# A change to a kernel

A Trainium2 kernel in raw Bass. Each change is traced through the code before it is run; then its result is given, and at the end why.

## The inputs

From the reference program:

~~~python
kernel_name = 'mk_flamingo_gated_d4_seqx_r8_1aeb56'
~~~

The reference program's inputs, by name, type and shape:

~~~text
x: float32 [8, 256, 128]
ctx_1024: float32 [8, 256, 128]
mask_SxS2_ik0: int32 [256, 256]
mask_BxS2_ik0: int32 [8, 256]
g_xattn: float32 [4]
g_ffn: float32 [4]
L0_xattn_Wq: float32 [128, 128]
L0_xattn_Wk: float32 [128, 128]
L0_xattn_Wv: float32 [128, 128]
L0_xattn_Wo: float32 [128, 128]
L0_xattn_q_norm_w: float32 [8]
L0_xattn_k_norm_w: float32 [8]
L0_ffn_Wqkv: float32 [6, 128, 3072]
L0_ffn_q_scale: float32 [6, 64]
L0_ffn_k_scale: float32 [6, 64]
L0_ffn_Wo: float32 [6, 1024, 128]
L0_ffn_ln_g: float32 [6, 128]
L0_ffn_ln_b: float32 [6, 128]
L0_ffn_W1: float32 [6, 128, 682]
L0_ffn_b1: float32 [6, 682]
L0_ffn_W2: float32 [6, 341, 128]
L0_ffn_b2: float32 [6, 128]
L1_xattn_Wq: float32 [128, 128]
L1_xattn_bq: float32 [128]
L1_xattn_Wk: float32 [128, 128]
L1_xattn_bk: float32 [128]
L1_xattn_Wv: float32 [128, 128]
L1_xattn_bv: float32 [128]
L1_xattn_Wo: float32 [128, 128]
L1_xattn_bo: float32 [128]
L1_ffn_Wr: float32 [128, 8]
L1_ffn_br: float32 [8]
L1_ffn_W1: float32 [8, 128, 128]
L1_ffn_b1: float32 [8, 128]
L1_ffn_W2: float32 [8, 128, 128]
L1_ffn_b2: float32 [8, 128]
L2_xattn_Wq: float32 [128, 128]
L2_xattn_Wk: float32 [128, 128]
L2_xattn_Wv: float32 [128, 128]
L2_xattn_Wo: float32 [128, 128]
L2_ffn_gate_w: float32 [8, 128]
L2_ffn_gate_b: float32 [8]
L2_ffn_expert_w: float32 [8, 128, 128]
L2_ffn_expert_b: float32 [8, 128]
L3_xattn_wq: float32 [128, 128]
L3_xattn_bq: float32 [128]
L3_xattn_wk: float32 [128, 128]
L3_xattn_bk: float32 [128]
L3_xattn_wv: float32 [128, 128]
L3_xattn_bv: float32 [128]
L3_xattn_wo: float32 [128, 128]
L3_xattn_bo: float32 [128]
L3_ffn_weight: float32 [128, 128]
L3_ffn_ln_gamma: float32 [128]
L3_ffn_ln_beta: float32 [128]
~~~

## The kernel

This version passes the check below. Parts that the changes do not touch are left out, as marked.

~~~python
from contextlib import ExitStack
import numpy as np
import concourse.bass as bass
from concourse import mybir
F32 = mybir.dt.float32
F32R = mybir.dt.float32r
BF16 = mybir.dt.bfloat16
I32 = mybir.dt.int32
ALU = mybir.AluOpType
ACT = mybir.ActivationFunctionType
AX = mybir.AxisListType
P = 128
NB, SEQ = 8, 256
# ... lines 14 to 16 left out
DEPTH, LHD, WIN = 6, 64, 32
INNER = HEADS * LHD
FFN_IN = int(P * 4 * 2 / 3)
FFC = -(-FFN_IN // P)
EXPERTS = 8
RSPAN = LHD + WIN
MASKED = -(2.0 ** 100)
C = 512
# ... lines 25 to 116 left out
class Core:
    def __init__(self, nc, ctx, a):
# ... lines 119 to 133 left out
        self.st = ctx.enter_context(nc.psum_tensor("st", [P, 4, C], F32))
        self.ov = ctx.enter_context(nc.psum_tensor("ov", [P, C], F32))
# ... lines 136 to 189 left out
def layernorm(g, use, src, out, eps, tmp, scale=None, shift=None):
# ... lines 191 to 196 left out
    with nc.Block() as block:
# ... lines 198 to 223 left out
        def _(dve):
            for c in range(4):
                dve.wait_ge(rstd, 2 * (base + c) + 2)
                dve.tensor_tensor(out(c), g.st[:, c, :], rs[:, c, :], ALU.mult).then_inc(normed, 1)
                if scale is not None:
# ... lines 229 to 372 left out
def cross_attention(g, l, q_all, k_all, mask2, tmp):
# ... lines 374 to 378 left out
    values_summed, out_ready = g.sem("x_values_summed"), g.sem("x_out_ready")
# ... lines 380 to 405 left out
    with nc.Block() as block:
        @block.tensor
        def _(pe):
# ... lines 409 to 419 left out
            def values(b):
                bank = take_bank(f"V{b}")
                for t in range(2):
                    at = b * SEQ + t * P
                    mm = pe.matmul(bank[:, t * P:(t + 1) * P], g.ctxT[:, at:at + P], g.wm(f"v{l}"), start=True, stop=True)
                mm.then_inc(ring_filled, 1)
# ... lines 426 to 441 left out
            def add_rows(r):
# ... lines 443 to 446 left out
                for x in range(2):
                    mm = pe.matmul(bank[:, x * SEQ:(x + 1) * SEQ], qmr[b % 2][rows, 2 * p + x, t * P:(t + 1) * P],
                                   ktr[rows, b * SEQ:(b + 1) * SEQ], start=l not in (1, 2), stop=True,
                                   skip_group_check=True)
                mm.then_inc(ring_filled, 1)
            def turn_maxima(b):
                bank = take_bank(f"T{b}")
                pe.wait_ge(max_twice, first + b + 1)
                for t in range(2):
                    mm = pe.transpose(bank[:, t * P:(t + 1) * P], mrow[b % 2][:, t, :, :].rearrange("p j i -> p (j i)"),
                                      g.f("ident"))
                mm.then_inc(ring_filled, 1)
# ... lines 459 to 471 left out
            def subtract_maxima(b, n):
# ... lines 473 to 476 left out
                for x in range(2):
                    sel = B_AT["selq"] + (2 * p + x) * P
                    mm = pe.matmul(st[:, j, x * SEQ:(x + 1) * SEQ], g.cb[rows, sel:sel + P], mt[b % 2][rows, :],
                                   start=False, stop=True, skip_group_check=True)
                mm.then_inc(scores_ready, 1)
            def run_of_scores(b, items):
                items = [(i[0], int(i[1:]) if i[0] == "S" else row_item(b, i)) for i in items]
                items = [(kind, n) for kind, n in items if kind == "S" or n < 16 * NB]
                for part in ([items] if l == 1 else [[i] for i in items]):
                    for kind, n in part:
# ... lines 487 to 490 left out
                    for kind, n in part:
# ... lines 492 to 495 left out
                    for kind, n in part:
                        if kind == "S":
                            subtract_maxima(b, n)
            def sum_values(b, quarter):
                i, sums, kc = quarter // 4, quarter // 2 % 2, quarter % 2
                p = i // 2
                if quarter % 8 == 0:
                    pe.wait_ge(probs_ready, 16 * (first + b) + 8 * (p + 1))
                if quarter == 0:
                    pe.wait_ge(v_staged, first + b + 1)
                    if b:
                        pe.wait_ge(out_ready, first + b)
                for c in range(4):
                    lhs = (g.cf[:, F_AT["sumpad"] + 32 * i:F_AT["sumpad"] + 32 * i + 32] if sums
                           else vpad[b % 2][:, kc, c * 160 + 32 * i:c * 160 + 32 * i + 32])
                    mm = pe.matmul(ov[32 * c:32 * c + 32, sums * SEQ:(sums + 1) * SEQ], lhs,
                                   pt[:, 8 * p + 4 * kc + c, i % 2 * SEQ:(i % 2 + 1) * SEQ],
                                   start=quarter == 0, stop=i == 3 and kc == 1, skip_group_check=True)
                mm.then_inc(values_summed, 1)
# ... lines 515 to 532 left out
            for b in range(NB):
                for run in runs_of(period):
# ... lines 535 to 537 left out
                    if kind == "Q":
                        sum_values(b, n)
                    if kind == "q" and b:
                        sum_values(b - 1, n)
# ... lines 542 to 547 left out
            for n in (int(item[1:]) for item in period if item[0] == "q"):
                sum_values(NB - 1, n)
            project_back(NB - 1)
        @block.scalar
        def _(act):
            act.preload_act_table_set(EXP_AND_LN)
            def stage_values(b):
# ... lines 555 to 557 left out
                else:
                    act.wait_ge(values_summed, 16 * (first + b - 1))
# ... lines 560 to 565 left out
            def probabilities(b, n):
                item = 16 * (first + b) + n
                act.wait_ge(scores_ready, item + 1)
                if b and n % 8 == 0:
                    act.wait_ge(values_summed, 16 * (first + b - 1) + n + 8)
# ... lines 571 to 606 left out
        def _(dve):
# ... lines 608 to 626 left out
            def normalise(b):
                dve.wait_ge(values_summed, 16 * (first + b + 1))
# ... lines 629 to 666 left out
GROUPS = 4
BATCHES = DEPTH * NB
STEPS = GROUPS * BATCHES
LAYER = GROUPS * NB
GQ = INNER // GROUPS
# ... lines 672 to 678 left out
def local_layers(g, t):
# ... lines 680 to 687 left out
    p_turned, p_copied = g.sem("l_probs_turned"), g.sem("l_probs_copied")
    values_gathered = g.sem("l_values_gathered")
    values_summed, values_out = g.sem("l_values_summed"), g.sem("l_values_out")
# ... lines 691 to 701 left out
    def chunk_at(N, lag):
        q, at = divmod(N - 2 * GROUPS + 1 - lag, 2 * GROUPS)
        return q if at == 0 and 0 <= q < BATCHES // 2 else None
# ... lines 705 to 712 left out
    with nc.Block() as block:
        @block.sync
        def _(sp):
            sp.dma_start(t.wf[:, :], g.a["wf"][:, cols(0, D_ALL - D_W1)]).then_inc(wf_loaded, 16)
            for N in range(STEPS):
# ... lines 718 to 731 left out
                    sp.dma_start(t.wf[:, :], g.a["wf"][:, cols(d, D_ALL - D_W1)]).then_inc(wf_loaded, 16)
        @block.tensor
        def _(pe):
            def project(N, j):
                d, k = N // LAYER, N % GROUPS
                wa = t.wa[d % 2]
                if j == 0 and N % LAYER == 0:
                    pe.wait_ge(w_loaded, d * 32 + 32)
                if j == 0 and k == 0:
                    pe.wait_ge(shifted, N // GROUPS + 1)
                if j == 0 and chunk_at(N - 3, 7) is not None:
                    pe.wait_ge(gated, FFC * chunk_at(N - 3, 7) + 2)
                if j == 1 and N >= 1:
                    pe.wait_ge(ring_act, 3 * N)
                if j == 2 and 1 <= N < AHEAD:
                    pe.wait_ge(ring_act, 3 * N - 1)
                if j == 2 and N >= AHEAD:
                    pe.wait_ge(exps_done, 2 * (N - AHEAD) + 1)
                out = bank(g, ("P0", "P1", "V")[j], N)
                if j < 2:
                    mm = pe.matmul(out, t.xs[:, j * P:(j + 1) * P], wa[:, k * C:(k + 1) * C], start=True, stop=True)
                else:
                    at = 2 * INNER + k * GQ
                    for tile in range(2):
                        mm = pe.matmul(out[:, tile * GQ:(tile + 1) * GQ], t.xs[:, tile * P:(tile + 1) * P],
                                       wa[:, at:at + GQ], start=True, stop=True, skip_group_check=True)
                mm.then_inc(filled, 1)
            def turn(N, k):
                for x in range(2):
                    pe.wait_ge(qk_normed, 2 * N + x + 1)
                    if x == 0 and k >= 1:
                        pe.wait_ge(exps_done, 2 * N)
                    if x == 1 and k + AHEAD - 1 < STEPS:
                        pe.wait_ge(ring_act, 3 * (N + AHEAD - 1) + 1)
                    out = bank(g, "QK"[x], k)
                    for cc in range(2):
                        at = k % GROUPS * C + x * GQ + cc * P
                        for tile in range(2):
                            mm = pe.transpose(out[:, cc * SEQ + tile * P:cc * SEQ + (tile + 1) * P], t.qk[:, tile, at:at + P], g.f("ident"))
                    mm.then_inc(turned, 1)
            def rows(N, k):
                out = [bank(g, f"R{hh}", k) for hh in range(2)]
                for hh in range(2):
                    for w in range(2):
                        band = B_AT["negband"] + w * SEQ
                        pe.matmul(out[hh][lane[w], :].rearrange("p (c k) -> p c k", c=2),
                                  g.cb[lane[hh], B_AT["ident"] + hh * LHD:B_AT["ident"] + (hh + 1) * LHD],
                                  g.cb[lane[hh], band:band + SEQ].unsqueeze(1).broadcast_to([LHD, 2, SEQ]),
                                  start=True, stop=False, skip_group_check=True)
                for c in range(2):
                    for q0, w, at, k0, n in ((0, 0, 0, 0, LHD), (LHD, 1, WIN, WIN, RSPAN),
                                             (P, 0, P, P, LHD), (P + LHD, 1, P + WIN, P + WIN, RSPAN),
                                             (P, 0, P + RSPAN, RSPAN, WIN)):
                        for hh in range(2):
                            mm = pe.matmul(out[hh][lane[w], c * SEQ + at:c * SEQ + at + n],
                                           t.qt[lane[hh], c, q0:q0 + LHD], t.kt[lane[hh], c, k0:k0 + n],
                                           start=False, stop=True, skip_group_check=True)
                mm.then_inc(rows_ready, 1)
            def turn_probs(N, k):
                pe.wait_ge(p_normed, 2 * N + 2)
                if chunk_at(N, 7) is not None:
                    pe.wait_ge(gated, FFC * chunk_at(N, 7) + 3)
                for tile in range(2):
                    if tile == 1:
                        ffn_bank_read(N)
                    for x in range(4):
                        c, hh = divmod(x, 2)
                        mm = pe.transpose(bank(g, f"T{tile}", k)[:, x * P:(x + 1) * P],
                                          t.pr[:, k % 2, hh, c, tile, :], g.f("ident"))
                    mm.then_inc(p_turned, 1)
            def ffn_bank_read(N):
                if chunk_at(N, 4) is not None:
                    pe.wait_ge(center_copied, chunk_at(N, 4) + 1)
                if chunk_at(N, 5) is not None:
                    pe.wait_ge(rstd, 2 * chunk_at(N, 5) + 1)
                if chunk_at(N, 8) is not None:
                    pe.wait_ge(updated, chunk_at(N, 8) + 1)
            def wait_for_rows(N, k):
                if k + AHEAD < STEPS:
                    pe.wait_ge(ring_act, 3 * (N + AHEAD) + 2)
# ... lines 812 to 838 stand in the diff
                pe.wait_ge(values_out, N + 1)
                if at == 0 and N:
                    pe.wait_ge(y_added, N // GROUPS)
                for c in range(2):
                    wo = D_WO + (2 * at + c) * P
                    mm = pe.matmul(g.sm[:, 0:SEQ], wa[:, wo:wo + P], t.o[:, c, :],
                                   start=at == c == 0, stop=at == GROUPS - 1 and c == 1, skip_group_check=True)
                mm.then_inc(out_filled, 1)
            def center(N, q):
                pe.wait_ge(f_shifted, 2 * q + 2)
                pe.matmul(ffn_bank(N), g.f("center"), t.fs[:, :], start=True, stop=True).then_inc(centered, 1)
            def mean_square(N, q):
                pe.wait_ge(squared, q + 1)
                pe.matmul(ffn_bank(N), g.f("mean"), t.fsq[:, :], start=True, stop=True).then_inc(variance, 1)
            def pairs(N, q):
                pe.wait_ge(normed, q + 1)
                for i in range(FFC):
                    if i == 1 and N + AHEAD < STEPS:
                        pe.wait_ge(ring_act, 3 * (N + AHEAD) + 3)
                    for x in range(2):
                        mm = pe.matmul(pair_banks(N, i)[x], t.wf[:, (x * FFC + i) * P:(x * FFC + i + 1) * P], t.xn[:, :],
                                       start=True, stop=True)
                    mm.then_inc(pair_filled, 1)
            def down(N, q):
                pe.wait_ge(gated, FFC * q + FFC)
                for i in range(FFC):
                    w2 = D_W2 - D_W1 + i * P
                    mm = pe.matmul(ffn_bank(N), t.wf[:, w2:w2 + P], t.h[:, i, :], start=i == 0, stop=i == FFC - 1)
                mm.then_inc(sum_filled, 1)
            def feed_forward(N):
                for lag, work in ((4, center), (5, mean_square), (7, pairs), (8, down)):
                    if chunk_at(N, lag) is not None:
                        work(N, chunk_at(N, lag))
            def step(N):
                if N + AHEAD < STEPS:
                    project(N + AHEAD, 0)
                    project(N + AHEAD, 1)
                if 1 <= N <= STEPS:
# ... lines 877 to 889 stand in the diff
                if N == 1:
# ... lines 891 to 899 stand in the diff
        def _(act):
            act.preload_act_table_set(EXP_AND_LN)
            def exps(N, k, hh):
                u = k % 2
                act.wait_ge(mins_ready, 2 * N + hh + 1)
                for x in range(4):
                    c, tile = divmod(x, 2)
                    kw = {"accum_out": t.ps[:, u, hh, x:x + 1]} if hh == 0 else {}
                    ins = act.activation(t.pr[:, u, hh, c, tile, :],
                                         bank(g, f"R{hh}", k)[:, x * P:(x + 1) * P], ACT.Exp, scale=-1.0,
                                         bias=t.mn[:, u, hh, x:x + 1], **kw)
                ins.then_inc(exps_done, 1)
            def squares(N, k, j):
                act.wait_ge(ring_dve, 2 * N + j + 1)
                if k >= 1:
                    act.wait_ge(sq_reduced, 2 * N + j - 1)
                act.activation(t.sq[:, j, :], bank(g, f"P{j}", k), ACT.Square).then_inc(ring_act, 1)
            def probs_to_sbuf(N, k, tile):
                act.wait_ge(p_turned, 2 * N + tile + 1)
                act.activation(t.pt[:, tile, :, :].rearrange("p x q -> p (x q)"), bank(g, f"T{tile}", k),
                               ACT.Copy).then_inc(p_copied, 1)
            def turned_to_sbuf(N, k):
                for x, dst in enumerate((t.qt, t.kt)):
                    act.wait_ge(turned, 2 * N + x + 1)
                    act.activation(dst[:, :, :].rearrange("p c s -> p (c s)"), bank(g, "QK"[x], k),
                                   ACT.Copy).then_inc(turn_copied, 1)
            def values_to_sbuf(N, k):
                act.wait_ge(filled, 3 * N + 3)
                at = k % VSLOTS * GQ
                act.activation(t.v[:, :, at:at + GQ], bank(g, "V", k).rearrange("p (t v) -> p t v", t=2),
                               ACT.Copy).then_inc(ring_act, 1)
            def inverse_norms(N):
                act.wait_ge(n2_ready, N + 1)
                act.activation(t.lnv[:, :, :], t.n2[:, :, :], ACT.Ln, scale=2.0 ** 20).then_inc(aown, 1)
                act.wait_ge(aown, N + 1)
                act.activation(t.rn[:, :, :], t.lnv[:, :, :], ACT.Exp, scale=-0.5,
                               bias=g.f("lnoff", 1)).then_inc(guess, 1)
            def sums_to_sbuf(N, k):
                act.wait_ge(values_summed, N + 1)
                if k >= 1:
                    act.wait_ge(out_filled, N)
                act.activation(t.o[:, :, :].rearrange("p c s -> p (c s)"), g.ov[:, :], ACT.Copy).then_inc(values_out, 1)
            def copy_centered(N, q):
                act.wait_ge(centered, q + 1)
                act.activation(t.fc[:, :], ffn_bank(N), ACT.Copy).then_inc(center_copied, 1)
            def inverse_root(N, q):
                act.wait_ge(variance, q + 1)
                act.activation(t.frs[:, :], ffn_bank(N), ACT.Ln, bias=g.f("eps5", 1)).then_inc(rstd, 1)
                act.wait_ge(rstd, 2 * q + 1)
                act.activation(t.frs[:, :], t.frs[:, :], ACT.Exp, scale=-0.5).then_inc(rstd, 1)
            def gelus(N, q):
                for i in range(FFC):
                    act.wait_ge(pair_filled, FFC * q + i + 1)
                    act.activation(t.gl[:, i, :], pair_banks(N, i)[1], ACT.Gelu,
                                   bias=t.wf[:, vec + 2 + FFC + i:vec + 3 + FFC + i]).then_inc(gelu_done, 1)
                act.preload_act_table_set(EXP_AND_LN)
            def feed_forward(N):
                for lag, work in ((4, copy_centered), (5, inverse_root), (7, gelus)):
                    if chunk_at(N, lag) is not None:
                        work(N, chunk_at(N, lag))
            def step(N):
                if 0 <= N < STEPS:
                    exps(N, N, 0)
# ... lines 963 to 975 stand in the diff
                    values_to_sbuf(N + AHEAD, N + AHEAD)
                if 1 <= N <= STEPS:
                    sums_to_sbuf(N - 1, N - 1)
                if chunk_at(N, 7) is not None:
                    act.preload_act_table_set(GELU)
                feed_forward(N)
            for N in range(-AHEAD, STEPS + 2 * GROUPS):
                step(N)
        @block.gpsimd
        def _(pool):
            def make_tables(d):
                pool.wait_ge(w_loaded, d * 32 + 32)
                for i, name in enumerate(("lqcos", "lqsin", "lkcos", "lksin")):
                    x, n = divmod(i, 2)
                    pool.tensor_tensor(t.tab[d % 2][:, n, :, x, :], g.f(name, 2 * LHD).rearrange("p (t k) -> p t k", t=2),
                                       t.qkscale[:, i, :].unsqueeze(1).broadcast_to([P, 2, LHD]), ALU.mult).then_inc(tables, 1)
            def rotate(N, k, j):
                pool.wait_ge(ring_dve, 2 * N + j + 1)
                at = k % GROUPS * C
                halves = [x.rearrange("p (h x k) -> p h x k", x=2, k=LHD // 2)
                          for x in (t.qk[:, j, at:at + C], t.ta[:, j, :], t.tb[:, j, :])]
                for x in range(2):
                    ins = pool.tensor_tensor(halves[0][:, :, x], halves[1][:, :, x], halves[2][:, :, 1 - x], ALU.add)
                ins.then_inc(ab_summed, 1)
            def normalise_probs(N, k):
                pool.wait_ge(recip_ready, N + 1)
                for hh in range(2):
                    p = t.pr[:, k % 2, hh, :, :, :].rearrange("p c t q -> p (c t) q")
                    pool.tensor_tensor(p, p, t.rs[:, k % 2, hh, :].unsqueeze(2).broadcast_to([P, 4, P]),
                                       ALU.mult).then_inc(p_normed, 1)
            def normalise(N, k):
                pool.wait_ge(rn_ready, N + 1)
                pool.wait_ge(ab_summed, 2 * N + 2)
                for x in range(2):
                    at = k % GROUPS * C + x * GQ
                    part = t.qk[:, :, at:at + GQ].rearrange("p t (h k) -> p t h k", k=LHD)
                    pool.tensor_tensor(part, part, t.rn[:, :, 4 * x:4 * x + 4].unsqueeze(3).broadcast_to([P, 2, 4, LHD]),
                                       ALU.mult).then_inc(qk_normed, 1)
            def feed_forward(N):
                q = chunk_at(N, 4)
                if q is not None:
                    pool.wait_ge(center_copied, q + 1)
                    pool.tensor_tensor(t.fsq[:, :], t.fc[:, :], t.fc[:, :], ALU.mult).then_inc(squared, 1)
                q = chunk_at(N, 5)
                if q is not None:
                    pool.wait_ge(rstd, 2 * q + 2)
                    pool.tensor_tensor(t.xn[:, :], t.fc[:, :], t.frs[:, :], ALU.mult).then_inc(scaled, 1)
            def step(N):
                if N + AHEAD < STEPS:
                    rotate(N + AHEAD, N + AHEAD, 0)
                    rotate(N + AHEAD, N + AHEAD, 1)
                if 0 <= N < STEPS:
                    normalise_probs(N, N)
                if 0 <= N + AHEAD < STEPS:
                    normalise(N + AHEAD, N + AHEAD)
                feed_forward(N)
                if N % LAYER == 14 and N // LAYER + 1 < DEPTH:
                    make_tables(N // LAYER + 1)
            make_tables(0)
            for N in range(-AHEAD, STEPS + 2 * GROUPS):
                step(N)
        @block.vector
        def _(dve):
            def shift(s):
                b = s % NB
                if s >= NB:
                    dve.wait_ge(updated, 4 * (s // NB - 1) + b // 2 + 1)
                for dst, src in ((t.xs[0:64, :], g.y[0:64, cols(b, SEQ)]),
                                 (t.xs[64:P, 1:SEQ], g.y[64:P, bass.ds(b * SEQ, SEQ - 1)])):
                    ins = dve.tensor_reduce(dst, src.unsqueeze(2), AX.X, ALU.max)
                ins.then_inc(shifted, 1)
            def minima(N, k):
                dve.wait_ge(rows_ready, N + 1)
                for hh in range(2):
                    dve.tensor_reduce(t.mn[:, k % 2, hh, :],
                                      bank(g, f"R{hh}", k).rearrange("p (x k) -> p x k", x=4),
                                      AX.X, ALU.min).then_inc(mins_ready, 1)
            def projected(N, k, j):
                dve.wait_ge(filled, 3 * N + j + 1)
                if N % LAYER == 0 and j == 0:
# ... lines 1056 to 1087 left out
            def shift_chunk(N, q):
                src = g.y[:, cols(q % 4)].rearrange("p (b s) -> p b s", b=2)
                dst = t.fs[:, :].rearrange("p (b s) -> p b s", b=2)
                if chunk_at(N, 3) is not None:
# ... lines 1092 to 1111 left out
            def feed_forward(N, parts):
                for lag, work in parts:
                    if chunk_at(N, lag) is not None:
                        work(N, chunk_at(N, lag))
            def step(N):
                if 0 <= N < STEPS:
                    minima(N, N)
                if 6 <= N < STEPS + GROUPS and N % GROUPS == 2:
                    add_output(N - 3, (N // GROUPS - 1) % NB)
                if N + AHEAD < STEPS:
                    projected(N + AHEAD, N + AHEAD, 0)
                    projected(N + AHEAD, N + AHEAD, 1)
                if 0 <= N < STEPS:
                    reciprocals(N, N)
                if N + AHEAD < STEPS:
# ... lines 1127 to 1129 left out
                if N + AHEAD + 2 < STEPS and (N + AHEAD) % GROUPS == 3:
# ... lines 1131 to 1133 left out
                if 0 <= N + AHEAD < STEPS:
# ... lines 1135 to 1137 left out
            for N in range(-AHEAD, STEPS + 2 * GROUPS):
# ... lines 1139 to 1214 left out
def moe_ffn(g, tmp):
# ... lines 1216 to 1243 left out
    with nc.Block() as block:
        @block.tensor
        def _(pe):
            def down(c, e):
                pe.wait_ge(gated, EXPERTS * c + e + 1)
                mm = pe.matmul(g.ov[:, :], g.wm(f"m2_{e}"), h[:, e % 4, :], start=e == 0, stop=e == EXPERTS - 1)
                if e == EXPERTS - 1:
                    mm.then_inc(out_filled, 1)
# ... lines 1252 to 1269 left out
        def _(dve):
            with dve.Fori(0, 4) as c:
                for e in range(EXPERTS):
                    dve.wait_ge(gelu_done, EXPERTS * c + e + 1)
                    for x in range(2):
                        part = h[:, e % 4, x * SEQ:(x + 1) * SEQ]
                        ins = dve.tensor_scalar(part, part, gate[:, :, :].rearrange("p b e -> p (b e)")[
# ... lines 1277 to 1286 left out
def soft_moe_ffn(g, tmp):
# ... lines 1288 to 1322 left out
    with nc.Block() as block:
# ... lines 1324 to 1342 left out
        def _(dve):
            with dve.Fori(0, 4) as c:
                for e in range(EXPERTS):
# ... lines 1346 to 1348 left out
                    for x in range(2):
                        part, into = h[:, e % 4, x * SEQ:(x + 1) * SEQ], acc[:, x * SEQ:(x + 1) * SEQ]
                        w = gate[:, :, :].rearrange("p b e -> p (b e)")[:, bass.ds((c * 2 + x) * EXPERTS + e, 1)]
                        if e == 0:
                            ins = dve.tensor_scalar(into, part, w, None, ALU.mult)
                        else:
                            ins = dve.scalar_tensor_tensor(out=into, in0=part, scalar=w, in1=into, op0=ALU.mult, op1=ALU.add)
# ... lines 1356 to 1473 left out
def lay_out(inputs):
# ... lines 1475 to 1479 left out
    for n, mm in (("mask_q", m), ("mask_k", m.T)):
        arr[n] = mm.reshape(2, P, SEQ).transpose(1, 0, 2).reshape(P, -1)
# ... lines 1482 to 1544 left out
~~~

## The check

Each version is built for the chip and then run in the instruction-level simulator with its race detector on. The run must end, and the outputs must be finite and agree with the reference within bounds. A version can fail by a data race, a semaphore race, a deadlock, NaN or inf, wrong values, a read of memory that it has not written, or a refusal by the build. The simulator fills memory that was never written with NaN and refuses most reads of bytes that still belong to an earlier tile.

## Change 1, to the kernel above

~~~diff
--- before.py
+++ after.py
@@ -812,27 +812,27 @@
                 elif k + AHEAD == STEPS:
                     pe.wait_ge(ring_act, 3 * (N + AHEAD))
                 pe.wait_ge(turn_copied, 2 * N + 4)
-            def sum_values(N, k):
-                if k == 1:
+            def sum_values(N, k, tiles=(0, 1)):
+                if k == 1 and 0 in tiles:
                     pe.wait_ge(values_out, N)
-                pe.wait_ge(p_copied, 2 * N + 1)
-                if k == STEPS - 1:
+                if k == STEPS - 1 and 0 in tiles:
                     pe.wait_ge(ring_act, 3 * N + 3)
                 slot = k % VSLOTS * GQ
                 parts = ((t.v[:, 0, :], 0, 0, P), (t.v[:, 1, :], 1, LHD, P), (t.vm[:, :], 1, 0, LHD))
                 for part, (v, tile, q0, q1) in enumerate(parts):
-                    if part == 1:
-                        pe.wait_ge(p_copied, 2 * N + 2)
+                    if tile not in tiles:
+                        continue
+                    if part < 2:
+                        pe.wait_ge(p_copied, 2 * N + part + 1)
                     if part == 2:
                         pe.wait_ge(values_gathered, 32 * N + 32)
-                        if k + 2 < STEPS:
-                            wait_for_rows(N + 1, k + 1)
                     for x in range(4):
                         c, hh = divmod(x, 2)
                         out = g.ov[lane[hh], c * SEQ + tile * P + q0:c * SEQ + tile * P + q1]
                         mm = pe.matmul(out, v[:, slot + x * LHD:slot + (x + 1) * LHD], t.pt[:, tile, x, q0:q1],
                                        start=True, stop=True, skip_group_check=True)
-                mm.then_inc(values_summed, 1)
+                if 1 in tiles:
+                    mm.then_inc(values_summed, 1)
             def project_back(N):
                 at = N % GROUPS
                 wa = t.wa[N // LAYER % 2]
@@ -877,13 +877,14 @@
                     turn_probs(N - 1, N - 1)
                 if N >= 2 and N + AHEAD < STEPS:
                     project(N + AHEAD, 2)
+                if 0 <= N + 1 < STEPS:
+                    turn(N + 1, N + 1)
                 if 2 <= N < STEPS + 2:
                     project_back(N - 2)
-                if 0 <= N + 1 < STEPS:
-                    turn(N + 1, N + 1)
+                burst = chunk_at(N, 7) is not None
                 if 2 <= N <= STEPS:
-                    sum_values(N - 1, N - 1)
-                if -1 <= N < 1:
+                    sum_values(N - 1, N - 1, (0, 1) if burst else (0,))
+                if -1 <= N < STEPS:
                     wait_for_rows(N, N)
                 if N < 2:
                     project(N + AHEAD, 2)
@@ -891,9 +892,11 @@
                     sum_values(N - 1, N - 1)
                 feed_forward(N)
                 if 0 <= N + 1 < STEPS:
-                    if chunk_at(N, 7) is not None:
+                    if burst:
                         pe.wait_ge(gated, FFC * chunk_at(N, 7) + 1)
                     rows(N + 1, N + 1)
+                if 2 <= N <= STEPS and not burst:
+                    sum_values(N - 1, N - 1, (1,))
             for N in range(-AHEAD, STEPS + 2 * GROUPS):
                 step(N)
         @block.scalar
@@ -963,13 +966,17 @@
                     exps(N, N, 1)
                 if N + AHEAD < STEPS:
                     squares(N + AHEAD, N + AHEAD, 0)
+                burst = chunk_at(N, 7) is not None
                 if 1 <= N <= STEPS:
                     probs_to_sbuf(N - 1, N - 1, 0)
-                    probs_to_sbuf(N - 1, N - 1, 1)
+                    if burst:
+                        probs_to_sbuf(N - 1, N - 1, 1)
                 if N + AHEAD < STEPS:
                     squares(N + AHEAD, N + AHEAD, 1)
                 if 0 <= N + 1 < STEPS:
                     turned_to_sbuf(N + 1, N + 1)
+                if 1 <= N <= STEPS and not burst:
+                    probs_to_sbuf(N - 1, N - 1, 1)
                 if N + AHEAD < STEPS:
                     inverse_norms(N + AHEAD)
                 if N + AHEAD < STEPS:
~~~

### Trace

1. The diff, hunk by hunk.
   - Hunk 1 (PE): `sum_values` gains `tiles`. The two guards move under `0 in tiles`, `p_copied` waits become per part, the inner `wait_for_rows(N + 1, k + 1)` goes, and `values_summed` is incremented only with tile 1. It touches PSUM `ov`, `t.pt`, `t.v`, `t.vm`.
   - Hunk 2 (PE step): `turn(N+1)` moves ahead of `project_back(N-2)`. `sum_values` takes tile 0 only unless `burst`. `wait_for_rows(N, N)` now runs for `-1 <= N < STEPS`.
   - Hunk 3 (PE step): tile 1 of `sum_values` follows `rows(N+1)` when not burst.
   - Hunk 4 (ACT step): outside bursts, `probs_to_sbuf(.., 1)` moves after `squares(.., 1)` and `turned_to_sbuf(N+1)`.

2. Constants. STEPS = 4·48 = 192, GROUPS = 4. `chunk_at(N, 7)` needs (N − 14) divisible by 8 and q in 0..23, so bursts are N = 14, 22, …, 198. AHEAD is defined in omitted lines. The call `if N < 2: project(N + AHEAD, 2)` and the three ring slots per step do not fix its value. `bank` is also omitted, so bank sharing has to be inferred from the waits.

3. Do the removed row waits survive? Before, inside `sum_values(N-1, k=N-1)` part 2, `if k + 2 < STEPS: wait_for_rows(N + 1, k + 1)` in callee terms means `wait_for_rows(N, N)` at the caller's N, for N + 1 < STEPS. That was for N from 2 up, with N = −1, 0 by the explicit line. N = 1 has a separate `if N == 1: sum_values(N - 1, N - 1)`, whose inner call gave `wait_for_rows(1, 1)`. The new range −1..191 covers N = 1 as well. At N = 191 there is one added call: k + AHEAD = 191 + AHEAD exceeds STEPS for AHEAD ≥ 2, and for AHEAD = 1 the elif gives `ring_act >= 3·192`. It then runs `pe.wait_ge(turn_copied, 2 * N + 4)` = 386.

4. Can `turn_copied` reach 386? `turned_to_sbuf` runs on ACT under `0 <= N + 1 < STEPS`, hence for steps 0..191, each with two increments: 2·192 = 384. PE `turn` has the same range. So `turn_copied` tops out at 384 if these are its only increments. The semaphore is named only by `turned_to_sbuf` in the printed lines, and at callee N its count after step N is 2N + 2, so a wait for 2N + 4 means step N + 1 turned. At N = 190 the wait is 384, exactly the total. At N = 191 it would be 386.

5. Is the call at N = 191 really reached? The new line is `if -1 <= N < STEPS: wait_for_rows(N, N)`, and the loop is `for N in range(-AHEAD, STEPS + 2 * GROUPS)`, which includes 191. STEPS = GROUPS · BATCHES with BATCHES = DEPTH · NB = 48, so 191 < 192 is true. `wait_for_rows` reads `if k + AHEAD < STEPS: …; elif k + AHEAD == STEPS: …; pe.wait_ge(turn_copied, 2 * N + 4)`. The last line is indented at function level, not under the elif, so it is unconditional. The old guard `k + 2 < STEPS` with k = N − 1 reads N + 1 < STEPS, which excluded precisely N = 191. Does `turn_copied` start at a nonzero count? Old waits at N = −1 ask for 2, met by turn 0's two copies; so base 0 is consistent, and any surplus of two would make every wait useless as a guard on `t.qt`.

6. Could another increment supply the missing two? The ACT block's printed functions are exps, squares, probs_to_sbuf, turned_to_sbuf, values_to_sbuf, inverse_norms, sums_to_sbuf and the feed-forward ones; only `turned_to_sbuf` names `turn_copied`. The PE `turn` reads `exps_done` and `ring_act`, not it. The omitted DVE lines hold other functions, but a copy out of the `QK` banks belongs to ACT. So PE at step 191 waits for ever on 386, unless an unseen line increments it.

7. Effects of the stop. PE sits in step 191 before `feed_forward(191)`, `rows` (skipped, since 192 is not < STEPS) and the tile 1 values for step 190. ACT then waits at `sums_to_sbuf(190)` in step 191 on `values_summed >= 191`, which comes only from the tile 1 call. The whole block hangs.

8. Remaining places, briefly. Steady order outside bursts: PE issues turn(N+1), sum tile 0, row wait, feed-forward, rows, sum tile 1. ACT copies tile 0, then `turned_to_sbuf(N+1)`, then tile 1. PE's row wait needs `turn_copied` 2N + 4, which ACT reaches after tile 0 and `squares 1` without needing tile 1. No cycle there.
   - Does `turn(N+1)` before `project_back(N-2)` tie up? `project_back` waits `values_out >= N-1`, raised by `sums_to_sbuf(N-2)` in ACT step N − 1, which precedes. `turn(N+1)` waits `exps_done >= 2(N+1)`, from ACT step N's exps, preceding its probs copies; and `ring_act` from `squares(N + AHEAD, 0)`, index (N + 1) + AHEAD − 1, also before tile 0's copy. That is reached.
   - `ov`: tile 0 of step N − 1 writes `g.ov` after `project_back(N-2)` waited for `values_out`, so the copy is done. Tile 1 comes later under the same wait.
   - `t.pt` tile 1 is rewritten by `probs_to_sbuf(N, 1)` after `p_turned` 2N + 2, which the in-order PE raises after `sum_values(N-1, tile 1)`. Closed by PE matmuls completing in program order.
   - `p_copied` counts stay 2 per step in order tile 0, tile 1.
   - `t.vm` gather: the `values_gathered` wait stays with part 2.
   - Burst steps, e.g. N = 14: tile 1 is copied before `squares 1`, and PE sums both tiles before the row wait, as before except for the wait's place.

9. Weighing. The moved and split sums are ordered by `p_copied`, `values_out` and PE order. The widened row wait asks at N = 191 for a count two above everything the printed lines increment, on every schedule. The forecast is a hang in the last steps of the local layers, found by the simulator.

Verdict before the run: it deadlocks (chance of passing: 9 in 100).

### Result

The version deadlocked.

~~~text
DeadlockException: Deadlock detected!
simulate(): machine quiescent with 11 timeline(s) still parked — deadlock:
  The program has branches, so an instruction said to be still to come may never run.
  Core 0: PE is stuck at I-17739 (EventSemaphore, just before kernel.py:866): l_turned_copied (Sem146) is 384 and must be >= 386. Everything found on this core that adds to it has run; ACT I-24422 (Activation, kernel.py:927) is the last in program order.
  Core 0: ACT is stuck at I-24449 (EventSemaphore, just before kernel.py:944): l_values_summed (Sem156) is 190 and must be >= 191. PE I-17752 (Matmult, kernel.py:832) would add 1, but comes 11 instructions after I-17739, where PE is stuck; 1 more instruction would add to it.
  Core 0: DVE is stuck at I-32884 (TensorScalarPtr, kernel.py:1117): f_sum_filled (Sem173) is 22 and must be >= 23. PE I-17742 (Matmult, kernel.py:866) would add 1, but comes 3 instructions after I-17739, where PE is stuck; 1 more instruction would a
~~~

## Trying a fix

Step 4 of the trace found it: PE parked at I-17739 has l_turned_copied (Sem146) at 384 against 386. ACT and DVE, in the message that is cut after them, wait on PE. The repair restores the old bound, N + 1 < STEPS, at the moved call.

~~~diff
--- before.py
+++ after.py
@@ -885,5 +885,5 @@
                 if 2 <= N <= STEPS:
                     sum_values(N - 1, N - 1, (0, 1) if burst else (0,))
-                if -1 <= N < STEPS:
+                if -1 <= N < STEPS - 1:
                     wait_for_rows(N, N)
                 if N < 2:
~~~

The last row wait now comes at N = 190 and asks for 384, which the 192 turns supply; step 191 then reaches its down product and tile 1 sum. No count changes. The remaining risk is one the stop may have hidden: outside bursts, feed_forward now precedes the wait for tile 1's copy, so a shared ffn_bank and T1 bank would race. Bank assignment is left out, but the run reached step 191 first, which favours a pass. Chance of passing: 83 in 100.

The patched version passed the check.

The run confirms the bound: with the last trip at N = 190 the program ends and passes the check; the patched version was not run on a chip. The patch cures the fault, adds no order, and gives up no reordering or split of the change. The forecast's worry about a shared `ffn_bank` and `T1` bank rested on left-out lines; the run reported no race there. No other printed call needs mending.

## Why change 1 failed

The rule is in the code: a semaphore wait must not ask for more than its increments total.

Before the change, `if k + 2 < STEPS:` around `wait_for_rows(N + 1, k + 1)` kept the last trip at N = 190, where wait and total are equal. Step 191 issues no `turn` and no `rows`, so it has nothing to guard.

A chip would hang too, since nothing can raise the count (not run). The Trainium skill's page on debugging hangs lists unsatisfiable semaphore waits among the causes.

The trace in hindsight. The forecast of a deadlock was right, and by the real cause: steps 4 and 5 decided it, and the patched version, which only moves the bound, passed. Step 4 has a false phrase: "for steps 0..191" should be steps −1 to 190, still 192 calls and 384 increments. Its count of 2N + 2 holds with N as the argument of `turned_to_sbuf`; ACT step N, which calls `turned_to_sbuf(N + 1)`, ends at 2N + 4. Step 4 also says that only `turned_to_sbuf` names the semaphore in the printed lines; `wait_for_rows` names it too, but only to wait, and no other printed line adds to it. Step 6 rested on left-out lines for other increments of `turn_copied`; the message settles that, since everything found that adds to it has run. Step 7's ACT stall is confirmed.

To carry over. When a wait moves out of a guarded call into a step loop with a new range, put the last trip's N into its threshold and compare it with the total of all increments of that semaphore.
